# A change to a kernel

A Trainium2 kernel in Tile for eight cores. Each change is traced through the code before it is run; then its result is given, and at the end why.

## The inputs

From the reference program:

~~~python
kernel_name = 'mk_seq_postln_d1_jaxref_r4_906d6c'
~~~

The reference program's inputs, by name, type and shape, before any split over the cores:

~~~text
L0_attn_x: bfloat16 [8, 512, 256]
L0_attn_W_in: bfloat16 [256, 768]
L0_attn_b_in: bfloat16 [768]
L0_attn_short_w: bfloat16 [768, 3]
L0_attn_short_b: bfloat16 [768]
L0_attn_W1: bfloat16 [3, 64]
L0_attn_b1: bfloat16 [64]
L0_attn_f1: bfloat16 [64]
L0_attn_W2: bfloat16 [64, 64]
L0_attn_b2: bfloat16 [64]
L0_attn_f2: bfloat16 [64]
L0_attn_W3: bfloat16 [64, 256]
L0_attn_b3: bfloat16 [256]
L0_attn_filter_bias: bfloat16 [256]
L0_attn_W_out: bfloat16 [256, 256]
L0_attn_b_out: bfloat16 [256]
L0_ffn_gate_w: bfloat16 [16, 256]
L0_ffn_w1: bfloat16 [16, 128, 256]
L0_ffn_w3: bfloat16 [16, 128, 256]
L0_ffn_w2: bfloat16 [16, 256, 128]
L0_ffn_sw1: bfloat16 [128, 256]
L0_ffn_sw3: bfloat16 [128, 256]
L0_ffn_sw2: bfloat16 [256, 128]
~~~

## The kernel

This version passes the check below.

~~~python
import math
import ml_dtypes
import numpy as np
from concourse import mybir, bass
from concourse.libnrt import PhysicalAddress, get_dma_mask_from_physical, logical_to_physical_core_id
A = mybir.ActivationFunctionType
OP = mybir.AluOpType
F32, BF, F16, F32R = mybir.dt.float32, mybir.dt.bfloat16, mybir.dt.float16, mybir.dt.float32r
L, D, H = 512, 256, 128
RND = 12582912.0
TWO_PI = 6.283185
def input_shard_spec():
    s = ("core_a", "core_b", "hbm")
    return {
        "L0_attn_x": (s, None, None),
        "L0_ffn_w1": (s, None, None),
        "L0_ffn_w3": (s, None, None),
        "L0_ffn_w2": (s, None, None),
    }
def _consts():
    k = np.arange(256) + 0.5
    ang = 2 * np.pi * np.outer(np.arange(512), k) / 512
    f = np.concatenate([np.cos(ang), -np.sin(ang)], 1)
    part = lambda a: np.ascontiguousarray(a.reshape(-1, 128, a.shape[1]).transpose(1, 0, 2))
    fa = part(f[:256]).astype(np.float16)
    fb = part(-f[256:]).astype(np.float16)
    inv = part(f[:256].T).astype(np.float16)
    t = np.arange(L, dtype=np.float64) / (L - 1)
    i = np.arange(L, dtype=np.float64)
    ph = 1e-4 * 2 * np.pi * i / L
    pe = np.stack([t, np.cos(ph), -np.sin(ph), np.ones(L)])[:, ::-1] / (2 * np.pi)
    pe_hi = pe.astype(np.float16)
    pes = np.zeros((68, L), np.float16)
    pes[0:4], pes[64:68] = pe_hi, pe_hi
    pes[32:36] = (pe - pe_hi).astype(np.float16)
    delta = np.abs(np.linspace(math.log(0.01) / 0.3, math.log(0.01) / 1.5, D))
    dec = np.exp(-t[:, None] * delta) * 2.0 ** (4 * (np.arange(L)[:, None] // 128))
    dec = part(dec).astype(np.float16)
    dout = part(np.exp(-delta[:, None] * (1 - t[None, :])) * 16.0).astype(np.float32)
    return dict(
        fa=fa, fb=fb, inv=inv, dec=dec, dout=dout,
        pe=pes,
        i16=np.eye(128).astype(np.float16),
        ibf=np.eye(128).astype(ml_dtypes.bfloat16),
    )
def kernel(tc, ins, outs):
    nc = tc.nc
    V, S, G, T = nc.vector, nc.scalar, nc.gpsimd, nc.tensor
    I = {k.replace("L0_", ""): v for k, v in ins.items()}
    C = {k: nc.inline_tensor(v, name="c_" + k) for k, v in _consts().items()}
    with tc.tile_pool(name="sb", bufs=1) as sb, \
            tc.tile_pool(name="wk", bufs=3) as wk, \
            tc.tile_pool(name="dr", bufs=1, space=bass.MemoryType.DRAM) as dr, \
            tc.tile_pool(name="ps", bufs=1, space=bass.MemoryType.PSUM) as ps:
        def bank(dt=F32, tag="u", bufs=4):
            return ps.tile([128, 512 if dt in (F32, F32R) else 1024], dt, name="b_" + tag, tag=tag, bufs=bufs)
        fbank = lambda dt=F32: bank(dt, "f", 2)
        mbank = lambda dt=F32: bank(dt, "m", 2)
        mm = lambda out, l, r, st, sp: T.matmul(out, lhsT=l, rhs=r, start=st, stop=sp)
        p3 = lambda ap, n: ap.rearrange("p (a b) -> p a b", a=n)
        def load(eng, name, shape, src, dt=BF, dst=None):
            t_ = sb.tile(shape, dt, name=name)
            eng.dma_start(out=t_[:] if dst is None else dst(t_), in_=src)
            return t_
        def cload(eng, key, shape, dt):
            return load(eng, "k_" + key, shape, C[key][:], dt)
        junk = sb.tile([128, 512], BF, name="junk")
        V.memset(junk[:], 0.0)
        xn = load(nc.sync, "xn", [128, 4, 256], I["attn_x"][0].rearrange("(n p) d -> p n d", p=128))
        ibf = cload(nc.scalar, "ibf", [128, 128], BF)
        w1f = sb.tile([4, 64], F32, name="w1f")
        w1s = sb.tile([68, 64], F16, name="w1s")
        V.memset(w1s[:], 0.0)
        f1b = load(nc.sync, "f1b", [4, 64], I["attn_f1"][:].unsqueeze(0).broadcast_to([4, 64]))
        w1a = load(nc.scalar, "w1a", [4, 64], I["attn_W1"][:], dst=lambda t_: t_[0:3, :])
        G.dma_start(out=w1a[3:4, :], in_=I["attn_b1"][:].unsqueeze(0))
        pe = cload(nc.sync, "pe", [68, 512], F16)
        wn = sb.tile([128, 2, 768], BF, name="wn")
        nc.scalar.dma_start(out=wn[:], in_=I["attn_W_in"][:].rearrange("(n p) w -> p n w", p=128))
        prm = sb.tile([6, 640], BF, name="prm")
        nc.sync.dma_start(out=prm[:, 0:384], in_=I["attn_short_w"][:].rearrange("(c p) k -> c (p k)", c=6))
        nc.scalar.dma_start(out=prm[:, 384:512], in_=I["attn_b_in"][:].rearrange("(c p) -> c p", c=6))
        G.dma_start(out=prm[:, 512:640], in_=I["attn_short_b"][:].rearrange("(c p) -> c p", c=6))
        w2a = load(nc.sync, "w2a", [65, 64], I["attn_W2"][:], dst=lambda t_: t_[0:64, :])
        G.dma_start(out=w2a[64:65, :], in_=I["attn_b2"][:].unsqueeze(0))
        sbz = sb.tile([128, 512], BF, name="sbz")
        V.memset(sbz[:], 0.0)
        G.dma_start(out=sbz[0:1, :], in_=I["attn_short_b"][256:768].unsqueeze(0))
        prm2 = sb.tile([2, 256], BF, name="prm2")
        G.dma_start(out=prm2[:, 0:128], in_=I["attn_filter_bias"][:].rearrange("(n p) -> n p", n=2))
        G.dma_start(out=prm2[:, 128:256], in_=I["attn_b_out"][:].rearrange("(n p) -> n p", n=2))
        warm = sb.tile([128, 2], F32, name="warm")
        V.memset(warm[:], 0.0)
        S.activation(warm[:, 1:2], warm[:, 0:1], A.Silu)
        f2b = load(nc.sync, "f2b", [65, 64], I["attn_f2"][:].unsqueeze(0).broadcast_to([65, 64]))
        dec = cload(nc.sync, "dec", [128, 4, 256], F16)
        fa = cload(nc.sync, "fa", [128, 2, 512], F16)
        i16 = cload(nc.sync, "i16", [128, 128], F16)
        e1 = load(nc.sync, "e1", [128, 2, 256], I["ffn_w1"][:].rearrange("e h d -> h e d"))
        e3 = load(nc.sync, "e3", [128, 2, 256], I["ffn_w3"][:].rearrange("e h d -> h e d"))
        e2 = load(nc.sync, "e2", [128, 2, 2, 128], I["ffn_w2"][:].rearrange("e (n p) h -> p e n h", p=128))
        w3a = load(G, "w3a", [65, 256], I["attn_W3"][:], F16, dst=lambda t_: t_[0:64, :])
        G.dma_start(out=w3a[64:65, :], in_=I["attn_b3"][:].unsqueeze(0))
        inv = cload(nc.sync, "inv", [128, 4, 256], F16)
        wo_b = load(nc.sync, "wo_b", [128, 2, 256], I["attn_W_out"][:].rearrange("(n p) w -> p n w", p=128))
        dout = cload(nc.sync, "dout", [128, 2, 512], F32)
        fb = cload(nc.sync, "fb", [128, 2, 512], F16)
        gw = load(nc.sync, "gw", [16, 256], I["ffn_gate_w"][:])
        s1 = load(nc.sync, "s1", [128, 256], I["ffn_sw1"][:])
        s3 = load(nc.sync, "s3", [128, 256], I["ffn_sw3"][:])
        s2 = load(nc.sync, "s2", [128, 2, 128], I["ffn_sw2"][:].rearrange("(n p) h -> p n h", p=128))
        ones = sb.tile([128, 128], BF, name="ones")
        V.memset(ones[:], 1.0)
        negh = sb.tile([128, 2], F32, name="negh")
        V.memset(negh[:], -0.5)
        epst = sb.tile([128, 1], F32, name="epst")
        V.memset(epst[:], 1e-5)
        rnd = sb.tile([128, 1], F32, name="rnd")
        V.memset(rnd[:], RND)
        xT = sb.tile([128, 2, 512], F16, name="xT")
        h1a = sb.tile([65, 512], F32, name="h1a")
        V.memset(h1a[64:65, :], 1.0)
        uT = sb.tile([128, 6, 514], F16, name="uT")
        V.memset(uT[:, :, 0:2], 0.0)
        xTb = sb.tile([128, 2, 512], F16, name="xTb")
        h2 = sb.tile([128, 4, 65], F16, name="h2")
        V.memset(h2[:, :, 64:65], 1.0)
        land = sb.tile([128, 8, 4, 256], BF, name="land")
        V.memset(land[:, :, 0, :], 0.0)
        G.memset(land[:, :, 2, :], 0.0)
        def xpose(kc, copy):
            b = mbank(BF)
            for n in range(4):
                T.transpose(b[:, n * 128:n * 128 + 128], xn[:, n, kc * 128:kc * 128 + 128], ibf[:])
            copy(xT[:, kc, :], b[:, 0:512])
        par = sb.tile([128, 34], F32, name="par")
        parh = sb.tile([128, 18], F16, name="parh")
        dg = sb.tile([128, 6, 3, 128], F16, name="dg")
        def params():
            b = mbank(BF)
            for j in range(5):
                src = prm[:, j:384:3] if j < 3 else prm[:, 128 * j:128 * j + 128]
                T.transpose(b[:, 6 * j:6 * j + 6], src, ibf[0:6, 0:6])
            V.tensor_copy(parh[:], b[:, 0:18])
            V.tensor_copy(par[:, 0:30], b[:, 0:30])
        def params2_mm():
            b = fbank(BF)
            for j in range(2):
                T.transpose(b[:, 2 * j:2 * j + 2], prm2[:, 128 * j:128 * j + 128], ibf[0:2, 0:2])
            return b
        P_ = lambda j, c: par[:, 6 * j + c:6 * j + c + 1]
        fbias = par[:, 30:32]
        def diag(c0, eng):
            w = parh[:].rearrange("p (k c) -> p c k", k=3)[:, c0:c0 + 2, :]
            for c in range(2):
                eng.tensor_tensor(dg[:, c0 + c], ibf[:].unsqueeze(1).broadcast_to([128, 3, 128]),
                                  w[:, c, :].unsqueeze(2).broadcast_to([128, 3, 128]), OP.mult)
        def in_mm(c):
            b = bank()
            for kc in range(2):
                mm(b[:], wn[:, kc, 128 * c:128 * c + 128], xT[:, kc, :], kc == 0, kc == 1)
            return b
        def in_ev(c, b, eng):
            if eng is S:
                S.activation(uT[:, c, 2:514], b[:], A.Identity, bias=P_(3, c))
            else:
                V.tensor_scalar(uT[:, c, 2:514], b[:], P_(3, c), None, OP.add)
        red = {}
        def turns_tmp(key, src, np_, w):
            red[key] = wk.tile([np_, w], F32, name="tmp", tag="tmp")
            S.activation(red[key][:], src, A.Identity, bias=rnd[0:np_, :])
        def turns_sub(key, src, np_, w):
            n_ = sb.tile([np_, w], F32, name=key)
            V.scalar_tensor_tensor(n_[:], red[key][:], -RND, src, OP.add, OP.subtract)
            return n_
        w2f = sb.tile([65, 64], F32, name="w2f")
        K = [sb.tile([128, 1024], F16, name=f"K{i}") for i in range(2)]
        fh = [sb.tile([65, 512], F16, name=f"fh{i}") for i in range(2)]
        def keep_warm(b, n):
            for _ in range(n):
                mm(b[:], junk[:, 0:128], junk[:], True, True)
        def filt2_mm():
            b = fbank()
            for n in range(4):
                mm(b[:, 64 * n:64 * n + 64], h1a[:, 128 * n:128 * n + 128], w2f[:], True, True)
            return b
        def fh_mm(blk):
            b = fbank() if blk == 0 else mbank()
            if blk == 0:
                lst = [(0, fa, 0), (1, fa, 1)]
            else:
                lst = [(2, fa, 0), (3, fa, 1), (0, fb, 0), (1, fb, 1)]
            for j, (hc, f, c) in enumerate(lst):
                mm(b[0:65, :], h2[:, hc, :], f[:, c, :], j == 0, j == len(lst) - 1)
            return b
        def k_mm(blk, half):
            b = bank() if blk else fbank()
            for j in range(2):
                c = half * 2 + j
                mm(b[:, 256 * j:256 * j + 256], fh[blk][:, 128 * c:128 * c + 128], w3a[:], True, True)
            return b
        def k_evac(blk, half, b, eng):
            dst = K[blk][:, 512 * half:512 * half + 512]
            if eng is S:
                S.activation(dst, b[:], A.Copy, scale=2.0 ** -6)
            else:
                V.tensor_scalar(dst, b[:], 2.0 ** -6, None, OP.mult)
        vm = sb.tile([128, 4, 256], F16, name="vm")
        def conv_mm(n, part=None, b=None):
            if part != 1:
                b = bank()
                mm(b[:], ones[:], sbz[:], True, False)
            for c in (range(4) if part is None else (0, 1) if part == 0 else (2, 3)):
                for k in range(3):
                    mm(b[:, 128 * c:128 * c + 128], uT[:, 2 + c, 128 * n + k:128 * n + k + 128], dg[:, 2 + c, k, :], False, (c, k) == (3, 2))
            return b
        x1d = [sb.tile([128, 256], F16, name=f"x1d{n}") for n in range(4)]
        def conv_x1(n, b):
            V.tensor_tensor(x1d[n][:], b[:, 0:256], dec[:, n, :], OP.mult)
        def conv_vm(n, b):
            V.scalar_tensor_tensor(vm[:, n, :], b[:, 256:512], 2.0 ** (-4 - 4 * n), x1d[n][:], OP.mult, OP.mult)
        Vf = [sb.tile([128, 1024], F16, name=f"V{i}") for i in range(2)]
        def v_mm(blk, half, tcs=(0, 1), b=None):
            b = bank() if b is None else b
            for tcn in tcs:
                for j in range(2):
                    c = half * 2 + j
                    mm(b[:, 256 * j:256 * j + 256], fa[:, tcn, 128 * c:128 * c + 128], vm[:, 2 * blk + tcn, :], (tcn, j) == (0, 0), (tcn, j) == (1, 1))
            return b
        def v_ev(blk, half, b):
            S.activation(Vf[blk][:, 512 * half:512 * half + 512], b[:], A.Copy, scale=0.25)
        x0 = sb.tile([128, 2, 512], F32R, name="x0")
        dx0 = sb.tile([128, 2, 512], F32, name="dx0")
        def x0_tap(c, k, eng):
            t_ = wk.tile([128, 512], F16, name=f"xt{k}")
            if eng is S:
                S.activation(t_[:], uT[:, c, k:k + 512], A.Identity, scale=P_(k, c))
                return t_
            eng.tensor_scalar(t_[:], uT[:, c, k:k + 512], P_(k, c), P_(4, c) if k == 2 else 0.0, OP.mult, OP.add)
            return t_
        def x0_add(ts, eng):
            eng.tensor_tensor(ts[0][:], ts[0][:], ts[1][:], OP.add)
        def x0_fin(c, blk, ts):
            tb = slice(256 * blk, 256 * blk + 256)
            G.tensor_tensor(x0[:, c, tb], ts[0][:, tb], ts[2][:, tb], OP.add)
        def x0_dec(c, blk):
            tb = slice(256 * blk, 256 * blk + 256)
            G.tensor_tensor(dx0[:, c, tb], x0[:, c, tb], dout[:, c, tb], OP.mult)
        def tr_mm(a1, a3, a2, b=None):
            b = mbank(BF) if b is None else b
            for n in range(2):
                T.transpose(b[:, 128 * n:128 * n + 128], a1(n), ibf[:])
                T.transpose(b[:, 256 + 128 * n:384 + 128 * n], a3(n), ibf[:])
                T.transpose(b[:, 512 + 128 * n:640 + 128 * n], a2(n), ibf[:])
            return b
        def tr_mm2(a1, a3, a2):
            b = tr_mm(a1, a3, a2, bank(BF))
            for kc in range(2):
                T.transpose(b[:, 768 + 16 * kc:784 + 16 * kc], gw[:, 128 * kc:128 * kc + 128], ibf[0:16, 0:16])
            return b
        mine = sb.tile([128, 2, 768], BF, name="mine")
        big = [sb.tile([128, 8, 768], BF, name=f"big{l}") for l in range(2)]
        shw = sb.tile([128, 768], BF, name="shw")
        gT = sb.tile([128, 2, 16], F16, name="gT")
        x2 = sb.tile([128, 4, 256], F16, name="x2")
        x2T = sb.tile([128, 2, 512], F16, name="x2T")
        cT = dr.tile([2, 16, 256], BF, name="cTd")
        cbc = sb.tile([128, 2, 16, 256], BF, name="cbc")
        m1 = sb.tile([128, 4, 1024], F16, name="m1")
        m0 = sb.tile([128, 2, 1024], F16, name="m0")
        P = [sb.tile([128, 1024], F16, name=f"P{i}") for i in range(3)]
        q4 = lambda ap: ap.rearrange("p (a b c) -> p a b c", a=2, b=2)
        def hsl(h):
            return slice(128 * h, 128 * h + 128)
        def mul_re(eng, dst, v, k, h):
            eng.tensor_tensor(p3(dst, 4)[:, :, hsl(h)], p3(v[:], 4)[:, :, hsl(h)], p3(k[:], 4)[:, :, hsl(h)], OP.mult)
        def mul_im(eng, dst, v, k, h):
            for r in range(2):
                eng.tensor_tensor(q4(dst)[:, r, :, hsl(h)], q4(v[:])[:, r, :, hsl(h)], q4(k[:])[:, 1 - r, :, hsl(h)], OP.mult)
        def cmul(eng, dst1, dst2, v, k):
            eng.tensor_tensor(dst1, v[:], k[:], OP.mult)
            eng.tensor_tensor(p3(dst2, 2), p3(v[:], 2), p3(k[:], 2)[:, ::-1, :], OP.mult)
        def csum(eng, dst, a, c, h=None):
            cut = (lambda t_, r: t_[:, 512 * r:512 * r + 512]) if h is None else (lambda t_, r: q4(t_)[:, r, :, hsl(h)])
            eng.tensor_tensor(cut(dst, 0), cut(a, 0), cut(a, 1), OP.subtract)
            eng.tensor_tensor(cut(dst, 1), cut(c, 0), cut(c, 1), OP.add)
        class LN:
            def __init__(self, src, dst):
                self.src, self.dst = src, dst
            def stats(self):
                st = wk.tile([128, 6], F32, name="st")
                V.bn_stats(st[:], self.src)
                self.mv = wk.tile([128, 2], F32, name="mv")
                V.bn_aggr(self.mv[:], st[:])
                self.rs = wk.tile([128, 1], F32, name="rs")
                ve = wk.tile([128, 1], F32, name="ve")
                V.tensor_scalar(ve[:], self.mv[:, 1:2], 1e-5, None, OP.add)
                G.tensor_tensor(self.rs[:], ve[:], negh[:, 0:1], OP.pow)
            def norm(self):
                V.tensor_scalar(self.dst, self.src, self.mv[:, 0:1], self.rs[:], OP.subtract, OP.mult)
            def norm_act(self):
                nm = wk.tile([128, 1], F32, name="nm")
                G.tensor_scalar(nm[:], self.mv[:, 0:1], -1.0, 0.0, OP.mult, OP.add)
                G.tensor_tensor(nm[:], nm[:], self.rs[:], OP.mult)
                S.activation(self.dst, self.src, A.Identity, bias=nm[:], scale=self.rs[:])
            def stats_act(self):
                st = wk.tile([128, 6], F32, name="st")
                V.bn_stats(st[:], self.src)
                self.mv = wk.tile([128, 2], F32, name="mv")
                V.bn_aggr(self.mv[:], st[:])
                self.rs = wk.tile([128, 1], F32, name="rs")
                sd = wk.tile([128, 1], F32, name="sd")
                S.activation(sd[:], self.mv[:, 1:2], A.Sqrt, bias=epst[:])
                V.reciprocal(self.rs[:], sd[:])
        y = [sb.tile([128, 2, 256], F32R, name=f"y{i}") for i in range(2)]
        def inv_mm(ps_, h):
            b = fbank()
            n = 4 * len(ps_)
            for i in range(n):
                c4 = i % 4
                mm(b[:, 0:256], ps_[i // 4][:, 256 * c4 + 128 * h:256 * c4 + 128 * h + 128], inv[:, c4, :], i == 0, i == n - 1)
            return b
        def y_ev(blk, h, b):
            V.tensor_tensor(y[blk][:, h, :], b[:, 0:256], dx0[:, h, 256 * blk:256 * blk + 256], OP.mult)
        def res_mm(n):
            b = mbank()
            for h in range(2):
                mm(b[:, 0:256], x0[:, h, 128 * n:128 * n + 128], wo2[:, h, :], h == 0, False)
            for kc in range(2):
                mm(b[:, 128 * kc:128 * kc + 128], xTb[:, kc, 128 * n:128 * n + 128], i16[:], False, False)
            return b
        def out_mm(n, h, b):
            blk, j = n // 2, n % 2
            mm(b[:, 0:256], y[blk][:, h, 128 * j:128 * j + 128], wo[:, h, :], False, h == 1)
        class LNPair:
            def __init__(self, srcs, dsts):
                self.srcs, self.dsts = srcs, dsts
                self.mv = wk.tile([128, 2, 2], F32, name="mvp")
                self.rs = wk.tile([128, 2], F32, name="rsp")
            def stats(self):
                st = [wk.tile([128, 6], F32, name=f"stp{j}") for j in range(2)]
                for j in range(2):
                    V.bn_stats(st[j][:], self.srcs[j])
                for j in range(2):
                    V.bn_aggr(self.mv[:, j, :], st[j][:])
                ve = wk.tile([128, 2], F32, name="vep")
                V.tensor_scalar(ve[:], self.mv[:, :, 1], 1e-5, None, OP.add)
                G.tensor_tensor(self.rs[:], ve[:], negh[:], OP.pow)
            def norm(self, j):
                V.tensor_scalar(self.dsts[j], self.srcs[j], self.mv[:, j, 0:1], self.rs[:, j:j + 1], OP.subtract, OP.mult)
        def x2t(n):
            bt = fbank(F16)
            for kc in range(2):
                T.transpose(bt[:, 128 * kc:128 * kc + 128], x2[:, n, 128 * kc:128 * kc + 128], i16[:])
            return bt
        def x2t_ev(n, bt):
            S.copy(x2T[:, :, 128 * n:128 * n + 128], p3(bt[:, 0:256], 2))
        bc = lambda ap: ap.broadcast_to([128, 2, 16])
        class Gate:
            def __init__(self, blk):
                self.blk = blk
            def logits(self):
                self.b = mbank()
                for j in range(2):
                    n = 2 * self.blk + j
                    for kc in range(2):
                        mm(self.b[:, 16 * j:16 * j + 16], x2T[:, kc, 128 * n:128 * n + 128], gT[:, kc, :], kc == 0, kc == 1)
            def top(self):
                l3 = p3(self.b[:, 0:32], 2)
                top = wk.tile([128, 2, 8], F32, name="top")
                for j in range(2):
                    V.max(top[:, j, :], self.b[:, 16 * j:16 * j + 16])
                self.th = wk.tile([128, 2, 16], F32, name="th")
                V.tensor_tensor(self.th[:], l3, bc(top[:, :, 0:1]), OP.subtract)
                S.activation(self.th[:], self.th[:], A.Tanh, scale=0.5)
                self.mk = wk.tile([128, 2, 16], F32, name="mk")
                V.tensor_tensor(self.mk[:], l3, bc(top[:, :, 3:4]), OP.is_ge)
            def weights(self):
                th, mk = self.th, self.mk
                den = wk.tile([128, 2, 16], F32, name="den")
                sm = wk.tile([128, 2, 1], F32, name="sm")
                self.cw = wk.tile([128, 2, 16], BF, name="cw")
                return [
                    lambda: (V.tensor_scalar(den[:], th[:], -1.0, 1.0, OP.mult, OP.add),
                             V.scalar_tensor_tensor(th[:], th[:], 1.0, mk[:], OP.add, OP.mult),
                             V.reciprocal(den[:], den[:])),
                    lambda: V.tensor_tensor(th[:], th[:], den[:], OP.mult),
                    lambda: V.tensor_reduce(sm[:], th[:], mybir.AxisListType.X, OP.add),
                    lambda: V.reciprocal(sm[:], sm[:]),
                    lambda: V.tensor_tensor(self.cw[:], th[:], bc(sm[:]), OP.mult),
                ]
            def spread(self):
                bt = mbank(BF)
                for j in range(2):
                    T.transpose(bt[0:16, 128 * j:128 * j + 128], self.cw[:, j, :], ibf[:])
                cs = wk.tile([16, 256], BF, name="cs")
                S.copy(cs[:], bt[0:16, 0:256])
                nc.sync.dma_start(out=cT[self.blk], in_=cs[:])
                for l in range(2):
                    es = slice(8 * l, 8 * l + 8)
                    nc.sync.dma_start(out=cbc[:, self.blk, es], in_=cT[self.blk, es].unsqueeze(0).broadcast_to([128, 8, 256]))
        act = sb.tile([128, 2, 17, 256], BF, name="act")
        def up(blk, u, mid=None):
            ba, bb = bank(), bank()
            units = [shw[:]] if u == 0 else [big[(u - 1) // 4][:, 2 * ((u - 1) % 4) + i, :] for i in range(2)]
            lo = 16 if u == 0 else 2 * (u - 1)
            n = len(units)
            dst = act[:, blk, lo:lo + n, :]
            xs = slice(256 * blk, 256 * blk + 256)
            for (bk, off) in ((ba, 0), (bb, 256)):
                for i, w in enumerate(units):
                    for kc in range(2):
                        mm(bk[:, 256 * i:256 * i + 256], w[:, off + 128 * kc:off + 128 * kc + 128], x2T[:, kc, xs], kc == 0, kc == 1)
                if mid and off == 0:
                    mid()
            sl = wk.tile([128, 512], BF, name="sl")
            S.activation(sl[:, 0:256 * n], ba[:, 0:256 * n], A.Silu)
            V.tensor_tensor(dst, p3(sl[:, 0:256 * n], n), p3(bb[:, 0:256 * n], n), OP.mult)
        def cmb(blk, u, eng):
            lo = 2 * (u - 1)
            dst = act[:, blk, lo:lo + 2, :]
            eng.tensor_tensor(dst, dst, cbc[:, blk, lo:lo + 2, :], OP.mult)
        fin = sb.tile([128, 4, 256], BF, name="fin")
        class Down:
            def __init__(self, n):
                self.n, self.r = n, fbank()[:, 0:256]
                for kc in range(2):
                    mm(self.r[:, 128 * kc:128 * kc + 128], x2T[:, kc, 128 * n:128 * n + 128], i16[:], kc == 0, False)
                self.add([16])
            def add(self, es):
                blk, j = self.n // 2, self.n % 2
                for e in es:
                    w = shw[:, 512:768] if e == 16 else big[e // 8][:, e % 8, 512:768]
                    mm(self.r, act[:, blk, e, 128 * j:128 * j + 128], w, False, e == 15)
            def ln(self):
                return LN(self.r, fin[:, self.n, :])
        def down(n):
            d = Down(n)
            d.add(range(16))
            return d.ln()
        pieces = ((0, 1), (1, 2), (2, 3), (3, 4))
        def send(cc, k):
            n0, n1 = pieces[k]
            r = cc.sems[k]
            for arm in tc.SwitchCoreId([mybir.EngineType.Pool], n=256):
                rank = arm.logical % 8
                phys = lambda q: logical_to_physical_core_id(arm.logical - rank + q, arm.node_id_4, trn_type="TRN2")
                pd = phys(0)
                if rank != 0:
                    pa = PhysicalAddress.from_phys(pd)
                    m = get_dma_mask_from_physical(arm.pa.phys % 128, pd % 128)
                    cc.remote_dma(land[:, rank, n0:n1], fin[:, n0:n1], remote_sem=r, pid=pa.pnc, routing_id=pa.rid, dma_engine_mask=m)
                else:
                    tot = sum(bin(get_dma_mask_from_physical(phys(q) % 128, pd % 128)).count("1") for q in range(1, 8))
                    if k == 0:
                        cc.wait_entry_barrier(synchronizes=[land[:]])
                    cc.wait_inc(r, tot, acquire=[land[:, :, n0:n1]])
        def store(k):
            o = outs[0][:].rearrange("b (n p) d -> p b n d", p=128)
            n0, n1 = pieces[k]
            nc.sync.dma_start(out=o[:, 0, n0:n1], in_=fin[:, n0:n1])
            for n in range(n0, n1):
                nc.sync.dma_start(out=o[:, 1:5, n], in_=land[:, 1:5, n])
                (nc.scalar if n == 3 else nc.sync).dma_start(out=o[:, 5:8, n], in_=land[:, 5:8, n])
        ET = mybir.EngineType
        order = tc.manual_schedule(engines={ET.PE, ET.Activation, ET.DVE, ET.Pool, ET.SP})
        order.__enter__()
        keep_warm(fbank(), 5)
        V.tensor_tensor(w1f[:], w1a[:], f1b[:], OP.mult)
        V.tensor_copy(w1s[0:4, :], w1f[:])
        V.tensor_copy(w1s[32:36, :], w1f[:])
        V.tensor_tensor(w1s[64:68, :], w1f[:], w1s[0:4, :], OP.subtract)
        xpose(0, V.tensor_copy)
        xpose(1, V.tensor_copy)
        V.memset(land[:, :, 1, :], 0.0)
        keep_warm(fbank(), 1)
        b1 = fbank()
        mm(b1[0:64, :], w1s[:], pe[:], True, True)
        keep_warm(fbank(), 1)
        params()
        turns_tmp("n1", b1[0:64, :], 64, 512)
        bu = {2: in_mm(2)}
        n1 = turns_sub("n1", b1[0:64, :], 64, 512)
        in_ev(2, bu[2], S)
        for c in (3, 4, 5):
            bu[c] = in_mm(c)
        S.activation(h1a[0:64, :], n1[:], A.Sin, scale=-TWO_PI)
        V.scalar_tensor_tensor(w2f[:], w2a[:], 1.0 / (2 * math.pi), f2b[:], OP.mult, OP.mult)
        in_ev(3, bu[3], V)
        diag(2, V)
        in_ev(4, bu[4], S)
        in_ev(5, bu[5], S)
        diag(4, G)
        bu[0] = in_mm(0)
        wo = sb.tile([128, 2, 256], F32R, name="wo")
        wo2 = sb.tile([128, 2, 256], F32R, name="wo2")
        b2 = filt2_mm()
        turns_tmp("n2", b2[:, 0:256], 128, 256)
        cv = [conv_mm(0)]
        in_ev(0, bu[0], S)
        bp = params2_mm()
        n2 = turns_sub("n2", b2[:, 0:256], 128, 256)
        V.tensor_copy(par[:, 30:34], bp[:, 0:4])
        S.activation(h2[:, :, 0:64], p3(n2[:], 4), A.Sin, scale=-TWO_PI)
        ts0 = [x0_tap(0, 0, S), x0_tap(0, 1, S), x0_tap(0, 2, G)]
        for h in range(2):
            G.tensor_scalar(wo2[:, h, :], wo_b[:, h, :], fbias[:, h:h + 1], 0.0, OP.mult, OP.add)
        x0_add(ts0, G)
        cv.append(conv_mm(1))
        xtb = lambda kc: V.tensor_scalar(xTb[:, kc, :], xT[:, kc, :], par[:, 32 + kc:33 + kc], None, OP.add)
        conv_x1(0, cv[0])
        xtb(0)
        conv_vm(0, cv[0])
        xtb(1)
        bu[1] = in_mm(1)
        bf0 = fh_mm(0)
        conv_x1(1, cv[1])
        conv_vm(1, cv[1])
        in_ev(1, bu[1], S)
        S.copy(fh[0][:], bf0[0:65, :])
        ts1 = [x0_tap(1, k, V) for k in range(3)]
        V.tensor_tensor(ts1[0][:], ts1[0][:], ts1[1][:], OP.add)
        trm = lambda l: tr_mm(*[(lambda n, t_=t_: t_[:, l, 128 * n:128 * n + 128]) for t_ in (e1, e3)], lambda n: e2[:, l, n, :])
        bv = [v_mm(0, 0), v_mm(0, 1)]
        bk = [k_mm(0, 0), k_mm(0, 1)]
        v_ev(0, 0, bv[0])
        v_ev(0, 1, bv[1])
        k_evac(0, 0, bk[0], S)
        k_evac(0, 1, bk[1], V)
        bt = [trm(0)]
        bf1 = fh_mm(1)
        cv = {2: conv_mm(2)}
        S.copy(mine[:, 0, :], bt[0][:, 0:768])
        S.copy(fh[1][:], bf1[0:65, :])
        S.copy(wo[:], wo_b[:])
        x0_fin(0, 0, ts0)
        x0_dec(0, 0)
        x0_fin(1, 0, ts1)
        gather = tc.collective(replica_groups=[list(range(8))], shared_outs=[big[0][:], big[1][:]], sems=2)
        cc = gather.__enter__()
        cast = lambda l: cc.remote_dma_broadcast_einops(big[l][:], mine[:, l, :], remote_sem=cc.sems[l], repeat="R p f -> S p R f")
        incs = [cast(0)]
        x0_dec(1, 0)
        for c in range(2):
            x0_fin(c, 1, (ts0, ts1)[c])
            x0_dec(c, 1)
        mul_re(V, m0[:, 0, :], Vf[0], K[0], 0)
        mul_im(V, m0[:, 1, :], Vf[0], K[0], 0)
        mul_re(V, m0[:, 0, :], Vf[0], K[0], 1)
        csum(V, P[0], m0[:, 0, :], m0[:, 1, :], 0)
        mul_im(V, m0[:, 1, :], Vf[0], K[0], 1)
        csum(V, P[0], m0[:, 0, :], m0[:, 1, :], 1)
        ib = [inv_mm(P[0:1], 0)]
        rb = [res_mm(0)]
        ib.append(inv_mm(P[0:1], 1))
        rb.append(res_mm(1))
        y_ev(0, 0, ib[0])
        conv_x1(2, cv[2])
        y_ev(0, 1, ib[1])
        conv_vm(2, cv[2])
        for h in range(2):
            for j in range(2):
                out_mm(j, h, rb[j])
        bk = [k_mm(1, 0), k_mm(1, 1)]
        k_evac(1, 0, bk[0], S)
        k_evac(1, 1, bk[1], S)
        ln = LNPair([rb[j][:, 0:256] for j in range(2)], [x2[:, j, :] for j in range(2)])
        ln.stats()
        bt = tr_mm2(lambda n: s1[:, 128 * n:128 * n + 128], lambda n: s3[:, 128 * n:128 * n + 128], lambda n: s2[:, n, :])
        S.copy(shw[:], bt[:, 0:768])
        for kc in range(2):
            S.copy(gT[:, kc, :].rearrange("p (l r) -> p l r", l=2), bt[:, 768 + 16 * kc:784 + 16 * kc].rearrange("p (r l) -> p l r", l=2))
        cv[3] = conv_mm(3)
        ln.norm(0)
        ln.norm(1)
        conv_x1(3, cv[3])
        conv_vm(3, cv[3])
        bv = [v_mm(1, h, (0,)) for h in range(2)]
        bx = [x2t(0)]
        bt = tr_mm(*[(lambda n, t_=t_: t_[:, 1, 128 * n:128 * n + 128]) for t_ in (e1, e3)], lambda n: e2[:, 1, n, :])
        bx.append(x2t(1))
        x2t_ev(0, bx[0])
        x2t_ev(1, bx[1])
        S.copy(mine[:, 1, :], bt[:, 0:768])
        V.tensor_tensor(m1[:, 0, :], Vf[0][:], K[1][:], OP.mult)
        cc.wait_inc(cc.sems[0], incs[0], acquire=[big[0][:]])
        G.tensor_tensor(p3(m1[:, 1, :], 2), p3(Vf[0][:], 2), p3(K[1][:], 2)[:, ::-1, :], OP.mult)
        incs.append(cast(1))
        csum(G, P[1], m1[:, 0, :], m1[:, 1, :])
        cc.wait_inc(cc.sems[1], incs[1], acquire=[big[1][:]])
        gather.__exit__(None, None, None)
        ga = Gate(0)
        ga.logits()
        up(0, 0)
        for h in range(2):
            v_mm(1, h, (1,), bv[h])
        v_ev(1, 0, bv[0])
        v_ev(1, 1, bv[1])
        ga.top()
        gw_ = ga.weights()
        m1q = lambda r, x: V.tensor_tensor(m1[:, 2 + x, 512 * r:512 * r + 512], Vf[1][:, 512 * r:512 * r + 512],
                                           K[0][:, 512 * (r ^ x):512 * (r ^ x) + 512], OP.mult)
        m1q(0, 0)
        m1q(0, 1)
        up(0, 1)
        gw_[0]()
        m1q(1, 0)
        gw_[1]()
        m1q(1, 1)
        gw_[2]()
        V.tensor_tensor(P[2][:, 512:1024], m1[:, 3, 0:512], m1[:, 3, 512:1024], OP.add)
        gw_[3]()
        up(0, 2)
        gw_[4]()
        V.tensor_tensor(P[2][:, 512:1024], P[2][:, 512:1024], P[1][:, 512:1024], OP.add)
        G.tensor_tensor(P[2][:, 0:512], m1[:, 2, 0:512], m1[:, 2, 512:1024], OP.subtract)
        G.tensor_tensor(P[2][:, 0:512], P[2][:, 0:512], P[1][:, 0:512], OP.add)
        G.memset(land[:, :, 3, :], 0.0)
        up(0, 3)
        up(0, 4, ga.spread)
        rb = [res_mm(2), res_mm(3)]
        ib = [inv_mm(P[2:3], 0), inv_mm(P[2:3], 1)]
        y_ev(1, 0, ib[0])
        y_ev(1, 1, ib[1])
        up(0, 5)
        for h in range(2):
            for j in range(2):
                out_mm(2 + j, h, rb[j])
        ln = LNPair([rb[j][:, 0:256] for j in range(2)], [x2[:, 2 + j, :] for j in range(2)])
        ln.stats()
        up(0, 6)
        ln.norm(0)
        ln.norm(1)
        up(0, 7)
        for u in (3, 4, 5, 6):
            cmb(0, u, G)
        def x2t_b():
            bx = [x2t(2), x2t(3)]
            x2t_ev(2, bx[0])
            x2t_ev(3, bx[1])
        up(0, 8, x2t_b)
        gb = Gate(1)
        gb.logits()
        up(1, 0)
        gb.top()
        gw_ = gb.weights()
        gw_[0]()
        cmb(0, 1, V)
        gw_[1]()
        cmb(0, 2, V)
        gw_[2]()
        up(1, 1)
        gw_[3]()
        cmb(0, 7, V)
        gw_[4]()
        cmb(0, 8, V)
        up(1, 2)
        up(1, 3)
        d0 = Down(0)
        d0.add(range(6))
        gb.spread()
        d0.add(range(6, 16))
        l0 = d0.ln()
        up(1, 4)
        l0.stats()
        up(1, 5)
        l0.norm()
        for u in (1, 2):
            cmb(1, u, G)
        up(1, 6)
        l1 = down(1)
        for u in (3, 4):
            cmb(1, u, V)
        l1.stats()
        cmb(1, 5, G)
        up(1, 7)
        l1.norm()
        cmb(1, 6, V)
        up(1, 8)
        cmb(1, 7, V)
        cmb(1, 8, V)
        S.activation(warm[:, 1:2], warm[:, 0:1], A.Sqrt)
        l2 = down(2)
        l2.stats_act()
        l2.norm()
        l3 = down(3)
        l3.stats_act()
        l3.norm()
        order.__exit__(None, None, None)
        with tc.collective(replica_groups=[list(range(8))], shared_outs=[land[:]], sems=4, alternate_barrier_sems=True) as cc:
            for k in range(4):
                send(cc, k)
                store(k)
~~~

## The check

Each version is built for the chip and then run in the instruction-level simulator with its race detector on. The run must end, and the outputs must be finite and agree with the reference within bounds. A version can fail by a data race, a semaphore race, a deadlock, NaN or inf, wrong values, a read of memory that it has not written, or a refusal by the build. The simulator fills memory that was never written with NaN and refuses most reads of bytes that still belong to an earlier tile. Tile gives a tile its slot at its first write; tiles of one tag take their slots in the order in which the code first writes them, while other ready work may be reordered; a deadlock over slots is found when the kernel is built. The race detector takes semaphore waits and drains, with what follows from them, as order. Queue order serves between TensorE's matmuls and transposes, except in the row-tile case below; on another engine it does not order a compute instruction's write after an earlier compute instruction's read, whatever the distance. It also counts as data races, when nothing orders them, two engines on one PSUM bank and 32-partition quadrant, reads included; two matmuls from different row tiles of one tiling mode into one bank and quadrant; and two Pool instructions in which different Q7 cores both read or both write the same 16 partitions, the cores being counted from each operand's start partition. A wait on an engine's compute instruction covers its earlier compute instructions. Most reads of SBUF or PSUM bytes last written under another tensor's name are refused, padding included.

## Change 1, to the kernel above

~~~diff
--- before.py
+++ after.py
@@ -390,7 +390,7 @@
                     lambda: V.tensor_tensor(self.cw[:], th[:], bc(sm[:]), OP.mult),
                 ]
             def spread(self):
-                bt = mbank(BF)
+                bt = mbank(BF) if self.blk else fbank(BF)
                 for j in range(2):
                     T.transpose(bt[0:16, 128 * j:128 * j + 128], self.cw[:, j, :], ibf[:])
                 cs = wk.tile([16, 256], BF, name="cs")
@@ -577,8 +577,8 @@
         conv_vm(3, cv[3])
         bv = [v_mm(1, h, (0,)) for h in range(2)]
         bx = [x2t(0)]
-        bt = tr_mm(*[(lambda n, t_=t_: t_[:, 1, 128 * n:128 * n + 128]) for t_ in (e1, e3)], lambda n: e2[:, 1, n, :])
         bx.append(x2t(1))
+        bt = tr_mm(*[(lambda n, t_=t_: t_[:, 1, 128 * n:128 * n + 128]) for t_ in (e1, e3)], lambda n: e2[:, 1, n, :], bank(BF))
         x2t_ev(0, bx[0])
         x2t_ev(1, bx[1])
         S.copy(mine[:, 1, :], bt[:, 0:768])
@@ -601,9 +601,9 @@
         m1q = lambda r, x: V.tensor_tensor(m1[:, 2 + x, 512 * r:512 * r + 512], Vf[1][:, 512 * r:512 * r + 512],
                                            K[0][:, 512 * (r ^ x):512 * (r ^ x) + 512], OP.mult)
         m1q(0, 0)
+        gw_[0]()
         m1q(0, 1)
         up(0, 1)
-        gw_[0]()
         m1q(1, 0)
         gw_[1]()
         m1q(1, 1)
@@ -617,17 +617,19 @@
         G.tensor_tensor(P[2][:, 0:512], P[2][:, 0:512], P[1][:, 0:512], OP.add)
         G.memset(land[:, :, 3, :], 0.0)
         up(0, 3)
-        up(0, 4, ga.spread)
+        up(0, 4)
         rb = [res_mm(2), res_mm(3)]
         ib = [inv_mm(P[2:3], 0), inv_mm(P[2:3], 1)]
         y_ev(1, 0, ib[0])
         y_ev(1, 1, ib[1])
-        up(0, 5)
-        for h in range(2):
-            for j in range(2):
-                out_mm(2 + j, h, rb[j])
+        def out_b():
+            for h in range(2):
+                for j in range(2):
+                    out_mm(2 + j, h, rb[j])
+        up(0, 5, out_b)
         ln = LNPair([rb[j][:, 0:256] for j in range(2)], [x2[:, 2 + j, :] for j in range(2)])
         ln.stats()
+        ga.spread()
         up(0, 6)
         ln.norm(0)
         ln.norm(1)
~~~

### Trace

**Step 1. Hunks in order.**
- Hunk 1: in `spread`, `bt` becomes `mbank(BF) if self.blk else fbank(BF)`. For blk 0 the tile moves from tag "m" (2 bufs) to tag "f" (2 bufs).
- Hunk 2: the `tr_mm` call for layer 1 moves after `x2t(1)` and takes `bank(BF)`, so tag "u" (4 bufs) instead of "m".
- Hunk 3: `gw_[0]()` moves ahead of `m1q(0, 1)` and `up(0, 1)`. It touches `th`, `mk` and `den`.
- Hunk 4: `ga.spread` leaves the middle of `up(0, 4)` and follows `ln.stats()`. The four `out_mm` calls become `out_b`, run in the middle of `up(0, 5)`.

**Step 2. Calls and shapes.** `tr_mm(a1, a3, a2, b=None)` now receives three lambdas and a tile, the tile being the fourth positional argument. The lambda body ends at the comma. `bank(BF)` is [128, 1024] bf16, 2048 bytes, one bank. The transposes fill columns 0 to 767 in runs of 128, and `S.copy(mine[:, 1, :], bt[:, 0:768])` reads exactly those. `fbank(BF)` is also 2048 bytes. In `spread`, rows 0:16 and columns 0:256 are written and the same region is read. PSUM stays at 4 + 2 + 2 = 8 banks. The transposes have bf16 input and bf16 output in runs of even length at aligned starts, which the Trainium skill's PSUM page says land at their own addresses.

**Step 3. Tag "u" around the moved transpose.** Does the extra tile meet a tile that cannot be freed? First writes run: `k_mm(1,0)`, `k_mm(1,1)`, `tr_mm2`, `conv_mm(3)`, `bv[0]`, `bv[1]`, the new `bt`, then `ba` and `bb` of `up(0, 0)`. Name the slots u0 to u3 for the first four.
- `bv[0]` takes u0 after `k_evac(1, 0, bk[0], S)`, and `bv[1]` takes u1 after the second evacuation.
- `bt` needs u2, freed by the S copies into `shw` and `gT`. Both come before it in the code and depend only on `tr_mm2`.
- `ba` needs u3, freed by `conv_x1(3, cv[3])` and `conv_vm(3, cv[3])`. These must already be done for the `bv` matmuls, which read `vm[:, 2, :]` and later `vm[:, 3, :]`. The first part reads tile 2 only, but V runs both calls before anything that waits on `up`.
- `bb` then finds u0 and u1 held by the open `bv` groups, whose second half `v_mm(1, h, (1,), bv[h])` follows `up(0, 0)` on PE. The slot it can take is u2, freed by `S.copy(mine[:, 1, :], ...)`.

**Step 4. Would `bb` be made to wait for u0 instead?** A strict rotation would assign u0 to the ninth tile of this list, and PE would then wait on `bv[0]` ahead of the matmul that finishes it. Tile, however, allocates slots from a free pool at first write, when a released slot is available. The slot of `bt` is released once its last accessor, the S copy, has completed. That copy sits behind `x2t_ev(0)` and `x2t_ev(1)`, whose PE sources `x2t(0)` and `x2t(1)` precede `up(0, 0)` and need only `ln.norm(0)` and `ln.norm(1)`. Nothing on that chain waits for a later PE instruction, so u2 comes free. The margin is thin: all four slots are occupied or just released here.

**Step 5. Later "u" tiles.** `up(0, 1)` needs two slots. `v_ev(1, 0)` and `v_ev(1, 1)` on S, plus the Silu and multiply of `up(0, 0)`, release all of them ahead in the code. Steady pairs follow as before. The open `bv` accumulations lie in banks that neither `bt` nor `up(0, 0)` uses, so a transpose clearing its bank's written bits does not reach them.

**Step 6. Tag "m".** After `rb[0]` and `rb[1]`, the order is now `ga.logits`, `res_mm(2)`, `res_mm(3)`, `gb.logits`, `gb.spread`. `ga.b` is read only by `ga.top`, whose V work precedes `m1q`. The two `rb` tiles are held from `res_mm` to `ln.norm`; when the second is first written, `ga.b` is already dead. With `ga.spread` gone from this tag, no third tile is claimed in that interval. `gb.logits` comes after both `ln.norm` calls.

**Step 7. Tag "f".** The order is `x2t(0)`, `x2t(1)`, `inv_mm(...,0)`, `inv_mm(...,1)`, `ga.spread`, `x2t(2)`, `x2t(3)`, `Down(0)`. The spread tile waits for `y_ev(1, 0, ib[0])`, which `out_b` also needs earlier. `x2t(2)` takes the slot of `ib[1]`, freed by `y_ev(1, 1)`. `x2t(3)` takes the spread's, freed by `S.copy(cs[:], bt[0:16, 0:256])`. That copy precedes `up(0, 6)`'s Silu on S. `gb.spread`, issued while `Down(0)` is open, still takes "m".

**Step 8. The V chain of hunk 3.** `gw_[0]` reads `th` after `S.activation(self.th[:], ..., A.Tanh)` and `mk` after `is_ge`, both issued in `ga.top`. The Tanh follows the `v_ev` copies on S and does not depend on `m1q(0, 1)` or `up(0, 1)`. V therefore waits and moves on. `gw_[1]` still follows; Tile supplies the same-engine waits on `th` and `den`.

**Step 9. `out_b` inside `up(0, 5)`.** PE issues the four `ba` matmul groups, then the `out_mm` calls, then `bb`. `out_mm` reads `y[1]`, written by `y_ev`, and V has no earlier wait on `up(0, 5)`. Silu needs `ba`, and the multiply needs `bb`, both reachable. The `rb` groups keep their order: `res_mm`, then `h` 0, then `h` 1, all without a new start flag, so the sum is unchanged. `ln.stats` reads after them through Tile's dependency on the tile.

**Step 10. Does `cbc` still arrive before use?** `cw` is written by `gw_[4]`, before the transpose. `cs` goes to `cT[0]`, then to `cbc[:, 0, ...]`; the DRAM tile is tracked too. The first reader is `cmb(0, 3, G)` after `up(0, 7)`, still behind `ga.spread` in the code. `cw` of `gb` is allocated later under `bufs=3`, so the live one is not displaced. The SP queue has nothing between that would need `cbc`.

**Step 11. Weighing.** No arithmetic changes, no collective wait moves, and each relocated producer still precedes its readers. The riskiest access is the first write of `bb` in `up(0, 0)` while both `bv` banks are open; it is closed by `S.copy(mine[:, 1, :], bt[:, 0:768])` releasing a slot from the free pool. Should the allocator rotate strictly, that place would deadlock at build. The forecast is a pass.

Verdict before the run: it passes the check (chance of passing: 80 in 100).

### Result

The version passed the check.

## Why change 1 passed

A near version deadlocked:

~~~text
concourse.bass_interp.DeadlockException: Deadlock detected!
Tile b_m_695 (needed by I-696, InstMatmult from kernel.py::395) is waiting for a slot of tag 'm' of pool 'ps' (bufs=2); all of that tag's slots are held by b_m_645, b_m_650.
If the tiles on a line above must be live at the same time, raise bufs= for their tag or give some of them another tag.
Core 0, ins I-697, InstMatmult from kernel.py::395 deadlocked waiting for instruction I-696, InstMatmult from kernel.py::395 to start in instruction I-697
Core 0, ins I-699, InstTensorCopy from kernel.py::397 deadlocked waiting for instruction I-696, InstMatmult from kernel.py::395 to complete in instruction I-699
[cut]
~~~

From that version to this one:

~~~diff
--- before.py
+++ after.py
@@ -391,5 +391,5 @@
                 ]
             def spread(self):
-                bt = mbank(BF)
+                bt = mbank(BF) if self.blk else fbank(BF)
                 for j in range(2):
                     T.transpose(bt[0:16, 128 * j:128 * j + 128], self.cw[:, j, :], ibf[:])
~~~

The change moves `ga.spread()` to just after `ln.stats()`, where both "m" tiles (`bufs=2`) are live: `rb = [res_mm(2), res_mm(3)]` stays in use until `ln.norm(0)` and `ln.norm(1)`. Those calls stand after `up(0, 6)`.

The near version kept `bt = mbank(BF)`. Its message says b_m_695 waits for tag 'm', with the slots held by b_m_645 and b_m_650. These are the two `rb` tiles: in the code's order they are the last two of that tag first written before `ga.spread`, and their numbers lie five apart, one for the tile and four for the matmuls of `res_mm`. The transposes could not start. `up(0, 6)`'s matmuls follow them on PE. Its `V.tensor_tensor` waits for those matmuls and stands ahead of both `ln.norm` calls on V. So the slots were never released.

`mbank(BF) if self.blk else fbank(BF)` breaks the cycle. At that point tag "f" last served `ib`, and `y_ev(1, 0, ib[0])` and `y_ev(1, 1, ib[1])` precede `up(0, 5)`'s multiply on V, so a slot comes free without any later PE work. For blk 1 the "m" tag serves again, since `gb.spread` follows both norms and `gb.b` is read out in `gb.top`.

Earlier, `ga.spread` ran inside `up(0, 4)`, before `res_mm(2)`, and so met no third tile. The deciding rule, that a tile waits at its first write for a free slot of its tag, comes from the message and the check's text; the engine order comes from the code.

On a chip. No chip run of this version is shown, and a pass in the simulator leaves that open.

The trace in hindsight. The forecast was right. Steps 6 and 7 decided it: "no third tile is claimed in that interval", and the spread's "f" slot waits only on `y_ev`. Step 6 did not spell out the cycle through `up(0, 6)`'s multiply on V.

Step 9 is false in "the four `ba` matmul groups": `up(0, 5)` has two units and two `kc`, so four matmuls in two accumulation groups. Step 3's "must already be done for the `bv` matmuls" fails for the first part, which reads only `vm[:, 2, :]`; its next sentence corrects that.

Step 11 put the greatest risk at `bb` in `up(0, 0)`, though the near version broke at the spread. The pass settles the doubt there about strict rotation, which was a guess: this schedule built.

To carry over. When a helper that claims a PSUM tile moves under a manual schedule, list the tiles of its tag that are live there, and, if they hold all of that tag's slots, check that the last reader of at least one of them does not stand behind work that follows the moved instructions on PE.
